# A change to a kernel

A Trainium2 kernel in raw Bass. Each change is traced through the code before it is run; then its result is given, and at the end why.

## The inputs

From the reference program:

~~~python
kernel_name = 'mk_gnn_preln_d4_gnn_r32_6e287a'
~~~

The reference program's inputs, by name, type and shape:

~~~text
x: float32 [3125, 256]
src: int32 [50000]
dst: int32 [50000]
edge_attr_64: float32 [50000, 64]
L0_gnn_W1: float32 [256, 256]
L0_gnn_b1: float32 [256]
L0_gnn_W2: float32 [256, 256]
L0_gnn_att_src: float32 [256]
L0_gnn_att_dst: float32 [256]
L0_gnn_b2: float32 [256]
L1_gnn_W1: float32 [64, 256]
L1_gnn_b1: float32 [256]
L1_gnn_W2: float32 [256, 256]
L1_gnn_b2: float32 [256]
L1_gnn_U1: float32 [512, 256]
L1_gnn_c1: float32 [256]
L1_gnn_U2: float32 [256, 256]
L1_gnn_c2: float32 [256]
L2_gnn_W_msg: float32 [512, 256]
L2_gnn_b_msg: float32 [256]
L2_gnn_W_upd: float32 [512, 256]
L2_gnn_b_upd: float32 [256]
L2_gnn_gamma: float32 [256]
L2_gnn_beta: float32 [256]
L3_gnn_W: float32 [256, 256]
L3_gnn_att_src: float32 [8, 32]
L3_gnn_att_dst: float32 [8, 32]
L3_gnn_bias: float32 [256]
L3_gnn_ln_gamma: float32 [256]
L3_gnn_ln_beta: float32 [256]
~~~

## The kernel

This version passes the check below. Parts that the changes do not touch are left out, as marked.

~~~python
import concourse.bass as bass
from concourse import mybir
from concourse.alu_op_type import AluOpType as ALU
from contextlib import ExitStack, contextmanager
FP32 = mybir.dt.float32
BF16 = mybir.dt.bfloat16
I32 = mybir.dt.int32
ACT = mybir.ActivationFunctionType
X_AXIS = mybir.AxisListType.X
P = 128
N = 3125
E = 50000
D = 256
HEADS = 8
RBF = 64
REAL_TILES = -(-N // P)
NT = REAL_TILES + 1
PAIRS = NT // 2
GROUP = 8
ROUND = 2 * GROUP
STEPS = -(-(E // P + REAL_TILES) // ROUND) * ROUND
# ... lines 22 to 35 left out
TW = D + HEADS
GW = D + 2 * HEADS
# ... lines 38 to 41 left out
class Ordered:
    def __init__(self, engine, semaphore):
        self.engine, self.semaphore, self.base, self.n = engine, semaphore, 0, 0
    def done(self, instruction):
        instruction.then_inc(self.semaphore, 1)
        self.n += 1
        self.engine.wait_ge(self.semaphore, self.base + self.n)
    def start(self, instruction):
        instruction.then_inc(self.semaphore, 1)
        self.n += 1
    @contextmanager
    def loop(self, low, high, per):
        start = self.base + self.n
        with self.engine.Fori(low, high) as it:
            self.base, self.n = start + (it - low) * per, 0
            yield it
            assert self.n == per, (self.n, per)
        self.base, self.n = start + (high - low) * per, 0
def gnn_four_layers(nc, x, src, dst, edge_attr, g1_w, g1_b, g2_w, g2_as, g2_ad, g2_b,
# ... lines 61 to 64 left out
    with ctx:
        def sb(name, shape, dt=FP32):
            return ctx.enter_context(nc.sbuf_tensor(name, shape, dt))
        def sem(name):
            return ctx.enter_context(nc.semaphore(name))
# ... lines 70 to 77 left out
        table_gate = dram("table_gate", (NT * P, D))
        table_msg = dram("table_msg", (NT * P, D))
        table_heads = dram("table_heads", (NT * P, TW))
        X = sb("X", [P, NT, D])
        acc = sb("acc", [P, NT, GW])
        H = sb("H", [P, NT, TW])
        HT = sb("HT", [P, NT, 2, P])
        Q = sb("Q", [P, NT * D])
        G = sb("G", [P, ROUND, GW])
# ... lines 87 to 92 left out
        w_c = sb("w_c", [P, 2, D + 2])
# ... lines 94 to 100 left out
        b_add = sb("b_add", [P, D])
        gam_msg = sb("gam_msg", [P, D])
        gam_heads = sb("gam_heads", [P, D])
# ... lines 104 to 107 left out
        parts_gate = sb("parts_gate", [3, D], BF16)
        ones_bf = sb("ones_bf", [3, P], BF16)
# ... lines 110 to 125 left out
        stats = sb("stats", [P, NT, 6])
        mean2 = sb("mean2", [P, NT])
        gap = sb("gap", [P, NT])
        var = sb("var", [P, NT])
# ... lines 130 to 137 left out
        banks = [PS[:, i, :] for i in range(8)]
# ... lines 139 to 170 left out
        G_b = [G[:, 0:GROUP, :], G[:, GROUP:ROUND, :], G_more[:, 0:GROUP, :], G_more[:, GROUP:ROUND, :]]
# ... lines 172 to 178 left out
        hidden = [Q[:, 2048 + b * 1024:3072 + b * 1024].rearrange("p (h e) -> p h e", h=2) for b in range(2)]
# ... lines 180 to 183 left out
        pads_set = sem("pads_set")
        consts = sem("consts")
        x_in = sem("x_in")
        edges_in = sem("edges_in")
        weights_in = sem("weights_in")
        rbf_copied = sem("rbf_copied")
        codes = sem("codes")
        codes_T = sem("codes_T")
        hist_oh = sem("hist_oh")
        hist_mm = sem("hist_mm")
        hist_add = sem("hist_add")
        counts = sem("counts")
        totals = sem("totals")
        deg_ready = sem("deg_ready")
        dinv_ready = sem("dinv_ready")
        tiles_known = sem("tiles_known")
        steps_known = sem("steps_known")
        steps_out = sem("steps_out")
        steps_in = sem("steps_in")
        shift_ready = sem("shift_ready")
        shifted = sem("shifted")
        slots_copied = sem("slots_copied")
        slots_ready = sem("slots_ready")
        seg_ready = sem("seg_ready")
        seg_T = sem("seg_T")
        seg_rows_ready = sem("seg_rows_ready")
        seg_stored = sem("seg_stored")
        seg_back = sem("seg_back")
        reset_ready = sem("reset_ready")
        reset_stored = sem("reset_stored")
        first_T = sem("first_T")
        first_ready = sem("first_ready")
        pe_go = sem("pe_go")
        dve_seq = sem("dve_seq")
# ... lines 218 to 223 stand in the diff
                if after is not None:
                    self.made = after.made
                    self.totals = {k: totals.get(k, 0) + after.totals.get(k, 0) for k in totals | after.totals}
            def __call__(self, what):
                if what not in self.made:
                    self.made[what] = sem(f"{self.name}_{what}")
                return self.made[what]
            def at(self, what, count):
                return self(what), self.totals.get(what, 0) + count
        norm = {"var": 1, "std": 1, "rstd": 1}
        pair_wise = {"tr": 4 * PAIRS, "ht": PAIRS, "mm": 4 * PAIRS, "row": NT, "stored": 16 * PAIRS}
        n0 = Phase("n0")
        n1 = Phase("n1", n0, norm | {"h": NT, "tr": 4 * PAIRS, "mm": 4 * PAIRS, "out": NT, "stored": 16 * PAIRS})
        n2 = Phase("n2", n1, pair_wise | {"agg": NT, "nd": NT})
        n3 = Phase("n3", n2, norm | {"h": NT, "tr": 4 * PAIRS, "ht": PAIRS, "xrow": NT, "stored": 16 * PAIRS})
# ... lines 239 to 245 stand in the diff
        four = {f"rows{b}": 16 * 4 * ROUNDS for b in range(4)}
        four |= {"idx_ready": 4 * ROUNDS, "onehot": STEPS, "mm": STEPS, "added": STEPS}
        g2 = Phase("g2", g0, four)
        g3 = Phase("g3", g2, four)
        eight = {f"rows{b}": 16 * GROUP * TURNS for b in range(LIVE)} | {f"reset{b}": 16 * ROUNDS for b in range(2)}
        eight |= {k: STEPS for k in ("onehot", "mm", "added", "oh_tr", "ad_mm", "as_tr")}
        eight |= {k: 2 * ROUNDS for k in ("idx_ready", "ad_copy", "small", "rho_in", "rho_ex", "rho", "rho_mm", "rescale")}
        eight |= {k: 4 * ROUNDS for k in ("oh_evac", "scan", "ex")}
        eight |= {"max_tr": (GROUP + 1) * 2 * ROUNDS}
        g4 = Phase("g4", g1, eight)
        REST = 16 * (2 + 1 + 1 + 7 + 1 + 2 + 1 + 3)
        gate = Phase("gate")
        prep = Phase("prep")
        def step_values(engine_type, row, start, count, top):
            return nc.values_load_multi_w_load_instructions(step_row[0:1, row, bass.ds(start, count)],
                                                            engines=[engine_type], min_val=0, max_val=top,
                                                            skip_runtime_bounds_check_because=
                                                            "the step table is worked out on the chip within its bounds")[1]
        def rounds(engine, body, count):
            body(0, True, False)
            with engine.Fori(1, count - 1) as it:
                body(it, False, False)
            body(count - 1, False, True)
# ... lines 269 to 280 stand in the diff
            seq.done(nc.vector.scalar_tensor_tensor(out=var[:, :], in0=var[:, :], scalar=1.0 / D, in1=gap[:, :],
                                                    op0=ALU.mult, op1=ALU.add))
            nc.vector.tensor_scalar(var[:, :], var[:, :], EPS, None, ALU.add).then_inc(ph("var"), 1)
            seq.engine.wait_ge(*ph.at("std", 1))
            seq.done(nc.vector.reciprocal(rstd[:, :], nmr[:, :]))
            nc.vector.scalar_tensor_tensor(out=nmr[:, :], in0=mean2[:, :], scalar=-0.5, in1=rstd[:, :],
                                           op0=ALU.mult, op1=ALU.mult).then_inc(ph("rstd"), 1)
        def norm_sqrt(act, ph):
            act.wait_ge(*ph.at("var", 1))
            nc.scalar.activation(nmr[:, :], var[:, :], ACT.Sqrt).then_inc(ph("std"), 1)
        def norm_relu_rows(act, ph):
            def pair(it, first_pair):
                for k in range(2):
                    if not first_pair:
                        act.wait_ge(*ph.at("tr", 4 * it - 2 + 2 * k))
                    t = 2 * it + k
                    nc.scalar.activation(rows[:, k:k + 1, :], X[:, bass.ds(t, 1), :], ACT.Relu,
                                         bias=nmr[:, bass.ds(t, 1)], scale=rstd[:, bass.ds(t, 1)]).then_inc(ph("h"), 1)
            act.wait_ge(*ph.at("rstd", 1))
            pair(0, True)
            with act.Fori(1, PAIRS) as it:
                pair(it, False)
        @block.sync
        def _(sp):
# ... lines 305 to 313 left out
            sp.dma_start(X[:, 0:N // P, :], x[0:full, :].rearrange("(t p) d -> p t d", p=P)).then_inc(x_in, 16)
            sp.dma_start(X[0:N - full, N // P, :], x[full:N, :]).then_inc(x_in, 16)
# ... lines 316 to 320 left out
            sp.dma_start(w_c[:, :, 0:D], blocks(g2_w)).then_inc(prep("w_in"), 16)
            sp.dma_start(w_heads[:, :, 0:D], blocks(a_w)).then_inc(prep("w_in"), 16)
            for i, v in enumerate((g2_as, g2_ad, a_as.rearrange("h c -> (h c)"), a_ad.rearrange("h c -> (h c)"))):
                sp.dma_start(att_vec[:, i, :], everywhere(v)).then_inc(prep("w_in"), 16)
# ... lines 325 to 345 left out
            def store_rows(ph, ready, table, rows_t, width):
                with sp.Fori(0, PAIRS) as it:
                    sp.wait_ge(*ph.at(ready, 2 * it + 2))
                    sp.dma_start(table[bass.ds(it * 2 * P, 2 * P), :].rearrange("(t p) d -> p t d", p=P),
                                 rows_t[:, bass.ds(2 * it, 2), 0:width]).then_inc(ph("stored"), 16)
            store_rows(n0, "out", table_gcn, acc, D)
            sp.wait_ge(*n0.at("mm", 4 * PAIRS))
            sp.dma_start(w_b[:, :, :], blocks(e_u2)).then_inc(rest, 16)
            sp.wait_ge(prep("gate_parts"), 1)
            for i in range(3):
                sp.dma_start(parts_gate[i:i + 1, :], part_gate[:, i, :]).then_inc(rest, 16)
# ... lines 357 to 359 left out
            sp.dma_start(slot_rows[1:STEPS * P + 1].rearrange("(q p e) -> p q e", p=ROWS, e=P), seg_rows).then_inc(seg_stored, 16)
            sp.dma_start(slot_rows[0:1].rearrange("(o e) -> o e", o=1), edge_pad[:, 0:1]).then_inc(seg_stored, 16)
            sp.wait_ge(seg_stored, 32)
            sp.dma_start(prev_rows, slot_rows[0:STEPS * P].rearrange("(q p e) -> p q e", p=ROWS, e=P)).then_inc(seg_back, 16)
            sp.wait_ge(reset_ready, 1)
            sp.dma_start(reset_rows[0:STEPS * P].rearrange("(q p e) -> p q e", p=ROWS, e=P), prev_rows).then_inc(reset_stored, 16)
            sp.dma_start(reset_rows[STEPS * P:STEPS * P + P].rearrange("(o e) -> o e", o=1), edge_pad[:, :]).then_inc(reset_stored, 16)
            sp.wait_ge(reset_stored, 32)
            def reset_loads(ph, heads):
                def one(it, b, reused):
                    if reused:
# ... lines 371 to 379 left out
            store_rows(n1, "row", table_gat, H, D + 1)
            reset_loads(g1, 1)
            sp.wait_ge(*n1.at("mm", 4 * PAIRS))
            sp.dma_start(w_c[:, :, 0:D], blocks(e_w2)).then_inc(gate("w_in"), 16)
            store_rows(n2, "xrow", table_gate, H, D)
            sp.wait_ge(rbf_copied, 48)
            def rbf_round(it, first_round):
                e0 = step_values(mybir.EngineType.SP, 1, ROUND * it, ROUND, E)
                for k in range(ROUND):
                    if not first_round:
                        sp.wait_ge(gate("rbf_T"), ROUND * (it - 1) + k + 1)
                    sp.dma_start(rbf_rows[:, k, :], rbf_pad[bass.ds(e0[k], P), :]).then_inc(gate(f"rbf{k // 4}"), 16)
# ... lines 392 to 403 stand in the diff
            full = N // P
            with sp.Fori(0, full // 2) as it:
                sp.wait_ge(*n5.at("xrow", 2 * it + 2))
                sp.dma_start(out[bass.ds(it * 2 * P, 2 * P), :].rearrange("(t p) d -> p t d", p=P),
                             X[:, bass.ds(2 * it, 2), :]).then_inc(out_stored, 16)
            sp.wait_ge(*n5.at("xrow", full + 1))
            sp.dma_start(out[full * P:N, :], X[0:N - full * P, full, :]).then_inc(out_stored, 16)
            sp.wait_ge(out_stored, 16 * (full // 2 + 1))
        @block.gpsimd
        def _(pool):
# ... lines 414 to 416 left out
            pool.memset(X[:, N // P:NT, :], 0.0).then_inc(pads_set, 1)
# ... lines 418 to 420 left out
            pool.memset(ones_bf[:, :], 1.0).then_inc(consts, 1)
            seq.done(pool.memset(ident[:, :], 0.0))
            pool.affine_select(out=ident[:, :], in_=ident[:, :], compare_op=ALU.not_equal, fill=1.0,
                               base=0, pattern=[[-1, P]], channel_multiplier=1).then_inc(consts, 1)
            pool.iota(iota_row[:, :], pattern=[[1, P]], base=0, channel_multiplier=0,
                      allow_small_or_imprecise_dtypes=True).then_inc(consts, 1)
            pool.iota(iota_bf[:, :], pattern=[[1, P]], base=0, channel_multiplier=0,
                      allow_small_or_imprecise_dtypes=True).then_inc(consts, 1)
# ... lines 429 to 436 stand in the diff
                            pool.wait_ge(*ph.at("mm", per * (turns * (it - 1) + b + 1)))
                        pool.tensor_copy(idx[:, b * per:(b + 1) * per],
                                         srcI[:, bass.ds(per * (turns * it + b), per)]).then_inc(ph("idx_ready"), 1)
                        pool.wait_ge(*ph.at("idx_ready", turns * it + b + 1))
                        pool.sem_inc(ph("go"), 1)
                        for k in range(per):
                            pool.indirect_dma_start(
# ... lines 444 to 449 stand in the diff
            fours = [G[:, 4 * q:4 * q + 4, :] for q in range(4)]
# ... lines 451 to 468 stand in the diff
            act.wait_ge(deg_ready, 1)
            nc.scalar.activation(dinv[:, :], tb[:, 2, :], ACT.Sqrt).then_inc(dinv_ready, 1)
            norm_sqrt(act, n0)
            norm_relu_rows(act, n0)
            def evac_transposed(ph, func, first_done=0):
                def pair(it, first_pair, last_pair):
                    if not first_pair:
                        act.wait_ge(*ph.at("mm", 4 * it))
                    act.wait_ge(*ph.at("tr", 4 * it + 4))
                    nc.scalar.activation(HTs.rearrange("p a b c -> p (a b c)"), banks[3], func).then_inc(ph("ht"), 1)
                return pair
            def attention_node_rows(ph, func, heads, rows_of):
                evac = evac_transposed(ph, func)
                def pair(it, first_pair, last_pair):
                    if rows_of is not None:
                        rows_of(it, first_pair)
                    evac(it, first_pair, last_pair)
                    for k in range(2):
                        act.wait_ge(*ph.at("mm", 4 * it + 2 * k + 2))
                        nc.scalar.activation(H[:, bass.ds(2 * it + k, 1), 0:D + heads],
                                             banks[4 + k][:, 0:D + heads].unsqueeze(1), ACT.Copy).then_inc(ph("row"), 1)
                rounds(act, pair, PAIRS)
            def attention_phase(ph, heads):
# ... lines 492 to 504 left out
                def scales(g, b, low, high):
                    for k in range(low, high):
                        nc.scalar.activation(G_b[b][:, k, 0:D], G_b[b][:, k, 0:D], ACT.Identity,
                                             scale=G_b[b][:, k, D:D + 1]).then_inc(ph("act_scaled"), 1)
# ... lines 509 to 530 left out
            def rows_pair(ph, consumed):
                def pair(it, first_pair, last_pair):
                    for k in range(2):
                        if not first_pair:
                            act.wait_ge(*ph.at("tr", 4 * it - 2 + 2 * k))
                            if consumed:
                                act.wait_ge(*ph.at("xrow", 2 * it - 1 + k))
                        t = 2 * it + k
                        nc.scalar.activation(rows[:, k:k + 1, :], X[:, bass.ds(t, 1), :], ACT.Relu,
                                             bias=nmr[:, bass.ds(t, 1)], scale=rstd[:, bass.ds(t, 1)]).then_inc(ph("h"), 1)
                return pair
            def keep_pair(ph):
                def pair(it):
                    act.wait_ge(*ph.at("tr", 4 * it + 4))
                    nc.scalar.activation(HT[:, bass.ds(2 * it, 2), :, :].rearrange("p a b c -> p a (b c)"),
                                         banks[3].rearrange("p (a c) -> p a c", a=2), ACT.Copy).then_inc(ph("ht"), 1)
# ... lines 547 to 649 left out
        def _(pe):
# ... lines 651 to 741 left out
            def attention_phase(ph, heads, scores):
# ... lines 743 to 809 left out
                rounds(pe, turn, TURNS)
            pe.wait_ge(prep("w_ready"), 2)
            node_products(n1, w_c, D + 2, "agg", ("row", "nd"))
            attention_phase(g1, 1, n1.at("nd", NT))
            def n2_pair(it, first_pair, last_pair):
                pe.wait_ge(*n2.at("h", 2 * it + 2))
                if not first_pair:
                    pe.wait_ge(*n2.at("ht", it))
                for k in range(2):
                    for c in range(2):
                        nc.tensor.transpose(banks[3][:, (2 * k + c) * P:(2 * k + c + 1) * P],
                                            rows[:, k, c * P:(c + 1) * P], ident[:, :]).then_inc(n2("tr"), 1)
            rounds(pe, n2_pair, PAIRS)
            pe.wait_ge(prep("rest_in"), REST)
            pe.wait_ge(gate("w_in"), 16)
            def rbf_T(it, q, j, reused):
                pe.wait_ge(gate(f"rbf{q}"), 64 * (it + 1))
                if reused:
                    pe.wait_ge(gate("cols"), j)
                pe.sem_inc(pe_go, 1)
                for k in range(4):
                    nc.tensor.transpose(banks[0][0:RBF, k * P:(k + 1) * P], rbf_rows[:, 4 * q + k, :],
                                        ident[:, :]).then_inc(gate("rbf_T"), 1)
            def hid_mm(j, q, reused):
                pe.wait_ge(gate("cols"), j + 1)
                for h in range(2):
                    if reused:
# ... lines 837 to 852 stand in the diff
            def gate_round(it, first_round, last_round):
                for q in range(4):
                    j = 4 * it + q
                    if not (last_round and q >= 2):
# ... lines 857 to 867 stand in the diff
            for k in range(4):
                scatter(ROUNDS - 1, 12 + k, g2, False)
            def n3_pair(it, first_pair, last_pair):
                pe.wait_ge(*n3.at("agg", it + 1))
                if not first_pair:
                    pe.wait_ge(*n3.at("ht", it))
                for k in range(2):
                    for c in range(2):
                        nc.tensor.transpose(banks[3][:, (2 * k + c) * P:(2 * k + c + 1) * P],
                                            rows[:, k, c * P:(c + 1) * P], ident[:, :]).then_inc(n3("tr"), 1)
                pe.wait_ge(*n3.at("ht", it + 1))
                for h in range(2):
                    if not first_pair:
                        pe.wait_ge(*n3.at("act", 2 * it - 1 + h))
                    for c in range(4):
                        moving = (HT[:, bass.ds(2 * it, 2), c, :] if c < 2 else HTs[:, :, c - 2, :])
                        nc.tensor.matmul(banks[1 + h][:, 0:2 * P], w_a[:, c, h * P:(h + 1) * P], moving,
                                         start=c == 0, stop=c == 3).then_inc(n3("hid"), 1)
                pe.wait_ge(*n3.at("act", 2 * it + 2))
                for k in range(2):
                    if not first_pair:
                        pe.wait_ge(*n3.at("out", 2 * it - 1 + k))
                    for h in range(2):
                        nc.tensor.matmul(banks[4 + k][:, 0:D], upd_T[:, h, k * P:(k + 1) * P], w_b[:, h, :],
                                         start=h == 0, stop=h == 1).then_inc(n3("mm"), 1)
            rounds(pe, n3_pair, PAIRS)
            node_products(n3b, w_msg, 2 * D, "h", ("row", "out"))
            def msg_T(j, q, reused):
                pe.wait_ge(*g3.at("onehot", 4 * j + 4))
                if reused:
                    pe.wait_ge(*g3.at("oh_evac", j))
                for k in range(4):
                    nc.tensor.transpose(banks[2][:, k * P:(k + 1) * P], onehot[:, (4 * q + k) % ROUND, :],
                                        ident[:, :]).then_inc(g3("oh_tr"), 1)
            def msg_q(j, q, tile_of, reused):
                pe.wait_ge(*g3.at("oh_evac", j + 1))
                for k in range(4):
                    if reused and k % 2 == 0:
                        pe.wait_ge(*g3.at("sum", 2 * j - 1 + k // 2))
                    nc.tensor.matmul(banks[k // 2][:, (k % 2) * D:(k % 2 + 1) * D], onehotT_msg[:, 4 * q + k, :],
                                     Q[:, bass.ds(tile_of[4 * q + k] * D, D)], start=True, stop=True).then_inc(g3("qmm"), 1)
            msg_T(0, 0, False)
            def msg_round(it, first_round, last_round):
                tile_of = step_values(mybir.EngineType.PE, 0, ROUND * it, ROUND, NT - 1)
                for q in range(4):
# ... lines 913 to 916 left out
                    if not (first_round and q == 0):
                        back = (q - 1) % 4
# ... lines 919 to 946 left out
        def _(dve):
# ... lines 948 to 1087 left out
            nc.vector.tensor_scalar(prev_rows, seg_rows, -BIG, None, ALU.mult).then_inc(reset_ready, 1)
            dve.wait_ge(first_T, QS)
            nc.vector.tensor_copy(first[:, :], banks[1][:, 0:STEPS]).then_inc(first_ready, 1)
# ... lines 1091 to 1093 left out
            def tiles_of(step0, count):
                return step_values(mybir.EngineType.DVE, 0, step0, count, NT - 1)
            def add_step(ph, step, k, reg, width, very_first):
                dve.wait_ge(*ph.at("mm", step + 1))
                if not very_first:
                    dve.wait_ge(*ph.at("added", step))
                nc.vector.tensor_tensor(acc[:, bass.ds(reg, 1), 0:width], acc[:, bass.ds(reg, 1), 0:width],
                                        banks[4 + k % 2][:, 0:width].unsqueeze(1), ALU.add).then_inc(ph("added"), 1)
            for k in range(ROUND):
                make_onehot(0, k, g0)
            def gcn_round(it, first_round, last_round):
                regs = tiles_of(ROUND * it, ROUND)
                for k in range(ROUND):
                    add_step(g0, ROUND * it + k, k, regs[k], D, first_round and k == 0)
                    if not last_round:
                        make_onehot(it + 1, k, g0)
            rounds(dve, gcn_round, ROUNDS)
            dve.wait_ge(*g0.at("added", STEPS))
            def score_columns(ph, heads, it, k):
                dve.wait_ge(*ph.at("row", 2 * it + k + 1))
                nc.vector.tensor_copy(nd[:, bass.ds(2 * it + k, 1), 0:2 * heads],
                                      banks[4 + k][:, D:D + 2 * heads].unsqueeze(1)).then_inc(ph("nd"), 1)
            dve.wait_ge(prep("rest_in"), REST)
            def n1_pair(it, first_pair, last_pair):
                for k in range(2):
                    if not first_pair:
                        dve.wait_ge(*n1.at("tr", 4 * it - 2 + 2 * k))
                    t = 2 * it + k
                    nc.vector.scalar_tensor_tensor(out=rows[:, k:k + 1, :], in0=acc[:, bass.ds(t, 1), 0:D],
                                                   scalar=dinv[:, bass.ds(t, 1)], in1=b_gcn[:, :].unsqueeze(1),
                                                   op0=ALU.mult, op1=ALU.add).then_inc(n1("agg"), 1)
                for k in range(2):
                    score_columns(n1, 1, it, k)
# ... lines 1127 to 1133 stand in the diff
                ade = att[:, 0:16 * GROUP].rearrange("p (k c) -> p k c", k=GROUP)
                asd, add_ = ade[:, :, 0:heads], ade[:, :, heads:w]
                top = att[:, 128:128 + n].rearrange("p (k h) -> p k h", k=GROUP)
                z = att[:, 192:192 + 3 * n].rearrange("p (a k h) -> p a k h", a=3, k=GROUP)
                zf = att[:, 192:192 + 3 * n]
                expo = att[:, 384:384 + 2 * n].rearrange("p (a k h) -> p a k h", a=2, k=GROUP)
                ex1 = att[:, 512:512 + n].rearrange("p (k h) -> p k h", k=GROUP)
# ... lines 1141 to 1145 left out
                def scans(turn_of, g, b, reused):
# ... lines 1147 to 1149 left out
                    if reused:
# ... lines 1151 to 1158 left out
                def adds(g, b, regs, first_group, last_groups):
# ... lines 1160 to 1212 left out
                def turn(it, first_turn, last_turn):
                    for b in range(LIVE):
# ... lines 1215 to 1220 left out
                        regs = tiles_of(GROUP * g, GROUP)
# ... lines 1222 to 1228 left out
                dve.wait_ge(*ph.at("added", STEPS))
            def attention_end(heads):
# ... lines 1231 to 1233 left out
                seq.done(nc.vector.tensor_tensor(ws, acc[:, :, D + heads:D + 2 * heads],
                                                 lonely[:, :].unsqueeze(2).broadcast_to([P, NT, heads]), ALU.add))
                seq.done(nc.vector.scalar_tensor_tensor(out=dn, in0=acc[:, :, D:D + heads], scalar=1e-16, in1=ws,
                                                        op0=ALU.add, op1=ALU.add))
                seq.done(nc.vector.reciprocal(dn, dn))
                seq.done(nc.vector.tensor_tensor(ws, ws, dn, ALU.mult))
                wide = [P, NT, heads, D // heads]
                seq.done(nc.vector.tensor_tensor(num, num, dn.unsqueeze(3).broadcast_to(wide), ALU.mult))
                seq.done(nc.vector.tensor_tensor(own, own, ws.unsqueeze(3).broadcast_to(wide), ALU.mult))
                seq.done(nc.vector.tensor_tensor(num, num, own, ALU.add))
            def on_tiles(row):
                return row[:, :].unsqueeze(1).broadcast_to([P, NT, D])
            attention_phase(g1, 1)
            attention_end(1)
            seq.done(nc.vector.tensor_tensor(acc[:, :, 0:D], acc[:, :, 0:D], on_tiles(b_gat), ALU.add))
            seq.done(nc.vector.scalar_tensor_tensor(out=X[:, :, :], in0=acc[:, :, 0:D], scalar=0.0, in1=X[:, :, :],
                                                    op0=ALU.max, op1=ALU.add))
            norm_stats(seq, X, n2)
            def n2_pair(it, first_pair, last_pair):
                for k in range(2):
                    t = 2 * it + k
                    dve.wait_ge(*n2.at("h", t + 1))
                    nc.vector.tensor_scalar(H[:, bass.ds(t, 1), 0:D], rows[:, k:k + 1, :], 0.5, None, ALU.mult).then_inc(n2("half"), 1)
                    nc.vector.tensor_tensor(X[:, bass.ds(t, 1), :], X[:, bass.ds(t, 1), :], rows[:, k:k + 1, :],
# ... lines 1258 to 1265 stand in the diff
                    nc.vector.tensor_scalar(onehot[:, kk, :], iota_row[:, :], dloc[:, bass.ds(4 * j + k, 1)], None,
                                            ALU.is_equal).then_inc(ph("onehot"), 1)
            def four_adds(ph, j, back, regs, very_first):
                for k in range(4):
                    add_step(ph, 4 * j + k, k, regs[k], D, very_first and k == 0)
            four_onehots(g2, 0, 0)
            four_onehots(g2, 1, 1)
            def gate_round(it, first_round, last_round):
                for q in range(4):
                    j = 4 * it + q
# ... lines 1276 to 1289 stand in the diff
            def n3_copy(it, first_pair):
# ... lines 1291 to 1297 stand in the diff
                    n3_copy(it + 1, False)
                for k in range(2):
                    t = 2 * it + k
                    dve.wait_ge(*n3.at("mm", 4 * it + 2 * k + 2))
                    nc.vector.tensor_tensor(X[:, bass.ds(t, 1), :], X[:, bass.ds(t, 1), :],
                                            banks[4 + k][:, 0:D].unsqueeze(1), ALU.add).then_inc(n3("out"), 1)
            rounds(dve, n3_pair, PAIRS)
            dve.wait_ge(*n3.at("out", NT))
            norm_stats(seq, X, n3b)
            def n3b_pair(it, first_pair, last_pair):
                for k in range(2):
                    t = 2 * it + k
                    dve.wait_ge(*n3b.at("row", t + 1))
                    nc.vector.tensor_tensor(Q[:, bass.ds(t * D, D)], banks[4 + k][:, D:2 * D], b_msg[:, :],
                                            ALU.add).then_inc(n3b("out"), 1)
                dve.wait_ge(*n3b.at("ht", it + 1))
                nc.vector.tensor_copy(HT[:, bass.ds(2 * it, 2), :, :].rearrange("p a b c -> p a (b c)"),
                                      HTs.rearrange("p a b c -> p a (b c)")).then_inc(n3b("kept"), 1)
# ... lines 1316 to 1324 stand in the diff
                for q in range(4):
                    j = 4 * it + q
                    if not (last_round and q >= 2):
                        four_onehots(g3, j + 2, q + 2)
                    dve.wait_ge(*g3.at(f"rows{q}", 64 * (it + 1)))
                    for k in (0, 2):
                        dve.wait_ge(*g3.at("qmm", 4 * j + k + 2))
                        r = G[:, 4 * q + k:4 * q + k + 2, 0:D]
                        nc.vector.tensor_tensor(r, r, banks[k // 2].rearrange("p (k d) -> p k d", k=2),
                                                ALU.add).then_inc(g3("sum"), 1)
                    if not (first_round and q == 0):
                        regs = tiles_of(4 * j - 4, 4)
                        four_adds(g3, j - 1, 0, regs, first_round and q == 1)
# ... lines 1338 to 1344 stand in the diff
                    dve.wait_ge(*n4.at("tr", 4 * it))
                nc.vector.tensor_copy(G[:, 0:2, 0:D], acc[:, bass.ds(2 * it, 2), 0:D]).then_inc(n4("agg"), 1)
            n4_copy(0, True)
            def n4_pair(it, first_pair, last_pair):
                if not last_pair:
                    n4_copy(it + 1, False)
                for k in range(2):
                    t = 2 * it + k
                    dve.wait_ge(*n4.at("row", t + 1))
                    nc.vector.bn_stats(stats[:, bass.ds(t, 1), :].rearrange("p a c -> p (a c)"),
                                       H[:, bass.ds(t, 1), 0:D].rearrange("p a c -> p (a c)")).then_inc(n4("stats"), 1)
            rounds(dve, n4_pair, PAIRS)
# ... lines 1357 to 1376 stand in the diff
                for k in range(2):
# ... lines 1378 to 1390 stand in the diff
        'L1_gnn_c2', 'L2_gnn_W_msg', 'L2_gnn_b_msg', 'L2_gnn_W_upd', 'L2_gnn_b_upd', 'L2_gnn_gamma', 'L2_gnn_beta',
        'L3_gnn_W', 'L3_gnn_att_src', 'L3_gnn_att_dst', 'L3_gnn_bias', 'L3_gnn_ln_gamma', 'L3_gnn_ln_beta']
def kernel(**inputs):
    import numpy as _np
    import concourse.bacc as _bacc
    from concourse import mybir as _mybir
# ... lines 1397 to 1407 left out
~~~

## The check

Each version is built for the chip and then run in the instruction-level simulator with its race detector on. The run must end, and the outputs must be finite and agree with the reference within bounds. A version can fail by a data race, a semaphore race, a deadlock, NaN or inf, wrong values, a read of memory that it has not written, or a refusal by the build. The simulator fills memory that was never written with NaN and refuses most reads of bytes that still belong to an earlier tile. The race detector takes semaphore waits and drains, with what follows from them, as order. Queue order serves between TensorE's matmuls and transposes, except in the row-tile case below; on another engine it does not order a compute instruction's write after an earlier compute instruction's read, whatever the distance. It also counts as data races, when nothing orders them, two engines on one PSUM bank and 32-partition quadrant, reads included; two matmuls from different row tiles of one tiling mode into one bank and quadrant; and two Pool instructions in which different Q7 cores both read or both write the same 16 partitions, the cores being counted from each operand's start partition. A wait on an engine's compute instruction covers its earlier compute instructions. Most reads of SBUF or PSUM bytes last written under another tensor's name are refused, padding included.

## Change 1, to the kernel above

~~~diff
--- before.py
+++ after.py
@@ -218,6 +218,8 @@
         pool_seq = sem("pool_seq")
         act_seq = sem("act_seq")
         out_stored = sem("out_stored")
+        acc_cleared = sem("acc_cleared")
+        bias_added = sem("bias_added")
         class Phase:
             def __init__(self, name, after=None, totals=None):
                 self.name, self.made, self.totals = name, {}, {}
@@ -239,7 +241,7 @@
         n3b = Phase("n3b", n3, {"agg": PAIRS, "tr": 4 * PAIRS, "ht": PAIRS, "mm": 4 * PAIRS, "out": NT, "w_in": 32})
         n4 = Phase("n4", n3b, norm | pair_wise | {"h": NT, "out": NT})
         n4b = Phase("n4b", n4, norm | {"agg": PAIRS, "tr": 4 * PAIRS, "ht": 2 * PAIRS, "mm": 10 * PAIRS, "row": NT,
-                                       "normed": NT, "w_in": 16})
+                                       "normed": NT, "w_in": 16, "xrow": NT, "gamma": NT})
         n5 = Phase("n5", n4b, norm | pair_wise | {"h": NT, "nd": NT})
         g0 = Phase("g0")
         g1 = Phase("g1")
@@ -269,12 +271,13 @@
         def norm_stats(seq, src_t, ph):
             with seq.loop(0, PAIRS, 2) as it:
                 for k in range(2):
-                    seq.done(nc.vector.bn_stats(stats[:, bass.ds(2 * it + k, 1), :].rearrange("p a c -> p (a c)"),
-                                                src_t[:, bass.ds(2 * it + k, 1), 0:D].rearrange("p a c -> p (a c)")))
+                    seq.start(nc.vector.bn_stats(stats[:, bass.ds(2 * it + k, 1), :].rearrange("p a c -> p (a c)"),
+                                                 src_t[:, bass.ds(2 * it + k, 1), 0:D].rearrange("p a c -> p (a c)")))
+            seq.engine.wait_ge(seq.semaphore, seq.base + seq.n)
             norm_scales(seq, ph)
         def norm_scales(seq, ph):
-            seq.done(nc.vector.tensor_tensor(mean2[:, :], stats[:, :, 1], stats[:, :, 4], ALU.add))
-            seq.done(nc.vector.tensor_tensor(gap[:, :], stats[:, :, 1], stats[:, :, 4], ALU.subtract))
+            seq.start(nc.vector.tensor_tensor(mean2[:, :], stats[:, :, 1], stats[:, :, 4], ALU.add))
+            seq.start(nc.vector.tensor_tensor(gap[:, :], stats[:, :, 1], stats[:, :, 4], ALU.subtract))
             seq.done(nc.vector.tensor_tensor(var[:, :], stats[:, :, 2], stats[:, :, 5], ALU.add))
             seq.done(nc.vector.scalar_tensor_tensor(out=gap[:, :], in0=gap[:, :], scalar=0.25, in1=gap[:, :],
                                                     op0=ALU.mult, op1=ALU.mult))
@@ -392,12 +395,12 @@
             rbf_round(0, True)
             with sp.Fori(1, ROUNDS) as it:
                 rbf_round(it, False)
-            sp.wait_ge(gate("added"), 1)
+            sp.wait_ge(bias_added, NT)
             sp.dma_start(b_add[:, :], everywhere(m_beta)).then_inc(n3("w_in"), 16)
             sp.wait_ge(*n3.at("hid", 8 * PAIRS))
             sp.dma_start(w_a[:, :, :], blocks(m_wu)).then_inc(n3("w_in"), 16)
             store_rows(n3b, "row", table_msg, H, D)
-            sp.wait_ge(*n3b.at("added", 1))
+            sp.wait_ge(bias_added, 2 * NT)
             sp.dma_start(b_add[:, :], everywhere(a_beta)).then_inc(n4("w_in"), 16)
             store_rows(n4b, "row", table_heads, H, TW)
             reset_loads(g4, HEADS)
@@ -429,8 +432,9 @@
             pool.iota(diff[:, :], pattern=[[1, P]], base=0, channel_multiplier=-1,
                       allow_small_or_imprecise_dtypes=True).then_inc(consts, 1)
             pool.iota(step_i[:, :], pattern=[[ROWS, QS]], base=0, channel_multiplier=1).then_inc(consts, 1)
-            def gather_rounds(ph, table, width, per, places):
+            def gather_rounds(ph, table, width, per, places, biased=False):
                 turns = len(places)
+                tiles = NT * per * turns // STEPS
                 def turn(it, first_turn):
                     for b, place in enumerate(places):
                         if not first_turn:
@@ -444,6 +448,10 @@
                                 out=place[:, k, 0:width], out_offset=None, in_=table,
                                 in_offset=bass.IndirectOffsetOnAxis(ap=idx[:, b * per + k:b * per + k + 1], axis=0)
                             ).then_inc(ph(f"rows{b}"), 16)
+                    if biased:
+                        for k in range(tiles):
+                            pool.tensor_tensor(X[:, bass.ds(tiles * it + k, 1), :], X[:, bass.ds(tiles * it + k, 1), :],
+                                               b_add[:, :].unsqueeze(1), ALU.add).then_inc(bias_added, 1)
                 turn(0, True)
                 with pool.Fori(1, STEPS // (per * turns)) as it:
                     turn(it, False)
@@ -451,18 +459,32 @@
             pool.wait_ge(*n0.at("stored", 16 * PAIRS))
             pool.wait_ge(slots_ready, 1)
             gather_rounds(g0, table_gcn, D, 4, fours)
+            pool.wait_ge(*n1.at("agg", NT))
+            pool.memset(acc[:, :, :], 0.0).then_inc(acc_cleared, 1)
             pool.wait_ge(*g0.at("mm", STEPS))
             pool.wait_ge(*n1.at("stored", 16 * PAIRS))
             gather_rounds(g1, table_gat, D + 1, GROUP, G_b)
+            pool.wait_ge(*n2.at("var", 1))
+            pool.memset(acc[:, :, 0:D], 0.0).then_inc(acc_cleared, 1)
             pool.wait_ge(*g1.at("mm", STEPS))
+            pool.wait_ge(*n2.at("xrow", NT))
             pool.wait_ge(*n2.at("stored", 16 * PAIRS))
-            gather_rounds(g2, table_gate, D, 4, fours)
+            pool.wait_ge(prep("rest_in"), REST)
+            gather_rounds(g2, table_gate, D, 4, fours, True)
+            pool.wait_ge(*n3.at("agg", PAIRS))
+            pool.memset(acc[:, :, 0:D], 0.0).then_inc(acc_cleared, 1)
             pool.wait_ge(*g2.at("mm", STEPS))
+            pool.wait_ge(*n3.at("w_in", 32))
+            pool.wait_ge(*n3b.at("h", NT))
             pool.wait_ge(*n3b.at("stored", 16 * PAIRS))
-            gather_rounds(g3, table_msg, D, 4, fours)
+            gather_rounds(g3, table_msg, D, 4, fours, True)
+            pool.wait_ge(*n4.at("agg", PAIRS))
+            pool.memset(acc[:, :, :], 0.0).then_inc(acc_cleared, 1)
             pool.wait_ge(*g3.at("mm", STEPS))
+            pool.wait_ge(*n4.at("w_in", 16))
+            pool.wait_ge(*n4b.at("h", NT))
             pool.wait_ge(*n4b.at("stored", 16 * PAIRS))
-            gather_rounds(g4, table_heads, TW, GROUP, G_b)
+            gather_rounds(g4, table_heads, TW, GROUP, G_b, True)
         @block.scalar
         def _(act):
             seq = Ordered(act, act_seq)
@@ -837,16 +859,14 @@
                         pe.wait_ge(gate("hid"), 2 * j - 1 + h)
                     nc.tensor.matmul(banks[2 + h], w_rbf[:, h * P:(h + 1) * P], rbf_cols[q % 2],
                                      start=True, stop=True).then_inc(gate("hid_mm"), 1)
-            def gate_mm(j, q, reused):
-                pe.wait_ge(gate("hid"), 2 * j + 2)
-                for k in range(4):
-                    if reused or k >= 2:
-                        pe.wait_ge(gate("gate"), 4 * j + k - 1)
-                    for h in range(2):
-                        nc.tensor.matmul(banks[6 + k % 2][:, 0:D], hidden[q % 2][:, h, k * P:(k + 1) * P],
-                                         w_c[:, h, 0:D], start=h == 0, stop=False)
-                    nc.tensor.matmul(banks[6 + k % 2][:, 0:D], ones_bf[:, :], parts_gate[:, :],
-                                     start=False, stop=True).then_inc(gate("gate_mm"), 1)
+            def gate_mm(j, q, k, reused):
+                if reused or k >= 2:
+                    pe.wait_ge(gate("gate"), 4 * j + k - 1)
+                for h in range(2):
+                    nc.tensor.matmul(banks[6 + k % 2][:, 0:D], hidden[q % 2][:, h, k * P:(k + 1) * P],
+                                     w_c[:, h, 0:D], start=h == 0, stop=False)
+                nc.tensor.matmul(banks[6 + k % 2][:, 0:D], ones_bf[:, :], parts_gate[:, :],
+                                 start=False, stop=True).then_inc(gate("gate_mm"), 1)
             rbf_T(0, 0, 0, False)
             rbf_T(0, 1, 1, True)
             hid_mm(0, 0, False)
@@ -857,11 +877,13 @@
                         rbf_T(it + (q + 2) // 4, (q + 2) % 4, j + 2, True)
                     if not (last_round and q == 3):
                         hid_mm(j + 1, q + 1, True)
-                    gate_mm(j, q, not (first_round and q == 0))
-                    if not (first_round and q == 0):
-                        back = (q - 1) % 4
-                        pe.wait_ge(gate("gated"), 4 * j)
-                        for k in range(4):
+                    pe.wait_ge(gate("hid"), 2 * j + 2)
+                    for k in range(4):
+                        gate_mm(j, q, k, not (first_round and q == 0))
+                        if not (first_round and q == 0):
+                            back = (q - 1) % 4
+                            if k == 0:
+                                pe.wait_ge(gate("gated"), 4 * j)
                             scatter(it if q else it - 1, 4 * back + k, g2, first_round and q == 1)
             rounds(pe, gate_round, ROUNDS)
             pe.wait_ge(gate("gated"), STEPS)
@@ -1127,7 +1149,7 @@
             rounds(dve, n1_pair, PAIRS)
             dve.wait_ge(*n1.at("agg", NT))
             dve.wait_ge(*n1.at("nd", NT))
-            seq.done(nc.vector.memset(acc[:, :, :], 0.0))
+            dve.wait_ge(acc_cleared, 1)
             def attention_phase(ph, heads):
                 w = 2 * heads
                 n = heads * GROUP
@@ -1258,8 +1280,7 @@
                                             ALU.add).then_inc(n2("xrow"), 1)
             rounds(dve, n2_pair, PAIRS)
             dve.wait_ge(*n2.at("xrow", NT))
-            nc.vector.tensor_tensor(X[:, :, :], X[:, :, :], on_tiles(b_add), ALU.add).then_inc(gate("added"), 1)
-            seq.done(nc.vector.memset(acc[:, :, 0:D], 0.0))
+            dve.wait_ge(acc_cleared, 2)
             def four_onehots(ph, j, q):
                 for k in range(4):
                     kk = (4 * q + k) % ROUND
@@ -1276,14 +1297,15 @@
                     if not (last_round and q >= 2):
                         four_onehots(g2, j + 2, q + 2)
                     dve.wait_ge(*g2.at(f"rows{q}", 64 * (it + 1)))
+                    if not (first_round and q == 0):
+                        regs = tiles_of(4 * j - 4, 4)
                     for k in range(4):
                         dve.wait_ge(gate("gate"), 4 * j + k + 1)
                         r = G[:, 4 * q + k, 0:D]
                         nc.vector.scalar_tensor_tensor(out=r, in0=gates[q % 2][:, k, :], scalar=1.0, in1=r,
                                                        op0=ALU.add, op1=ALU.mult).then_inc(gate("gated"), 1)
-                    if not (first_round and q == 0):
-                        regs = tiles_of(4 * j - 4, 4)
-                        four_adds(g2, j - 1, 0, regs, first_round and q == 1)
+                        if not (first_round and q == 0):
+                            add_step(g2, 4 * j - 4 + k, k, regs[k], D, first_round and q == 1 and k == 0)
             rounds(dve, gate_round, ROUNDS)
             four_adds(g2, STEPS // 4 - 1, 0, tiles_of(STEPS - 4, 4), False)
             dve.wait_ge(*g2.at("added", STEPS))
@@ -1291,7 +1313,7 @@
                 if not first_pair:
                     dve.wait_ge(*n3.at("tr", 4 * it))
                 nc.vector.tensor_copy(rows[:, :, :], acc[:, bass.ds(2 * it, 2), 0:D]).then_inc(n3("agg"), 1)
-            dve.wait_ge(gate("added"), 1)
+            dve.wait_ge(bias_added, NT)
             n3_copy(0, True)
             def n3_pair(it, first_pair, last_pair):
                 if not last_pair:
@@ -1316,9 +1338,7 @@
             rounds(dve, n3b_pair, PAIRS)
             dve.wait_ge(*n3b.at("out", NT))
             dve.wait_ge(*n3b.at("kept", PAIRS))
-            dve.wait_ge(*n3.at("w_in", 32))
-            nc.vector.tensor_tensor(X[:, :, :], X[:, :, :], on_tiles(b_add), ALU.add).then_inc(n3b("added"), 1)
-            seq.done(nc.vector.memset(acc[:, :, 0:D], 0.0))
+            dve.wait_ge(acc_cleared, 3)
             four_onehots(g3, 0, 0)
             four_onehots(g3, 1, 1)
             def msg_round(it, first_round, last_round):
@@ -1338,7 +1358,7 @@
             rounds(dve, msg_round, ROUNDS)
             four_adds(g3, STEPS // 4 - 1, 0, tiles_of(STEPS - 4, 4), False)
             dve.wait_ge(*g3.at("added", STEPS))
-            dve.wait_ge(*n3b.at("added", 1))
+            dve.wait_ge(bias_added, 2 * NT)
             dve.wait_ge(*g3.at("mm", STEPS))
             def n4_copy(it, first_pair):
                 if not first_pair:
@@ -1357,20 +1377,23 @@
             dve.wait_ge(*n4.at("stats", NT))
             norm_scales(seq, n4)
             def scaled_add(ph, t_in):
-                with seq.loop(0, PAIRS, 4) as it:
+                gamma = (gam_msg if ph is n4 else gam_heads)[:, :].unsqueeze(1)
+                def add_(t):
+                    nc.vector.tensor_tensor(X[:, bass.ds(t, 1), :], X[:, bass.ds(t, 1), :],
+                                            t_in[:, bass.ds(t, 1), 0:D], ALU.add).then_inc(ph("xrow"), 1)
+                def pair(it, first_pair, last_pair):
                     for k in range(2):
                         t = 2 * it + k
                         dve.wait_ge(*ph.at("normed", t + 1))
-                        seq.done(nc.vector.tensor_tensor(t_in[:, bass.ds(t, 1), 0:D], t_in[:, bass.ds(t, 1), 0:D],
-                                                         (gam_msg if ph is n4 else gam_heads)[:, :].unsqueeze(1), ALU.mult))
-                        if ph is n4:
-                            seq.done(nc.vector.tensor_tensor(X[:, bass.ds(t, 1), :], X[:, bass.ds(t, 1), :],
-                                                             t_in[:, bass.ds(t, 1), 0:D], ALU.add))
-                        else:
-                            ins = nc.vector.tensor_tensor(X[:, bass.ds(t, 1), :], X[:, bass.ds(t, 1), :],
-                                                          t_in[:, bass.ds(t, 1), 0:D], ALU.add)
-                            seq.done(ins)
-                            dve.sem_inc(ph("xrow"), 1)
+                        nc.vector.tensor_tensor(t_in[:, bass.ds(t, 1), 0:D], t_in[:, bass.ds(t, 1), 0:D],
+                                                gamma, ALU.mult).then_inc(ph("gamma"), 1)
+                        if not (first_pair and k == 0):
+                            dve.wait_ge(*ph.at("gamma", t))
+                            add_(t - 1)
+                rounds(dve, pair, PAIRS)
+                dve.wait_ge(*ph.at("gamma", NT))
+                add_(NT - 1)
+                dve.wait_ge(*ph.at("xrow", NT))
             scaled_add(n4, H)
             norm_stats(seq, X, n4b)
             def n4b_pair(it, first_pair, last_pair):
@@ -1378,13 +1401,12 @@
                     score_columns(n4b, HEADS, it, k)
             rounds(dve, n4b_pair, PAIRS)
             dve.wait_ge(*n4b.at("nd", NT))
-            dve.wait_ge(*n4.at("w_in", 16))
-            seq.done(nc.vector.tensor_tensor(X[:, :, :], X[:, :, :], on_tiles(b_add), ALU.add))
-            seq.done(nc.vector.memset(acc[:, :, :], 0.0))
+            dve.wait_ge(acc_cleared, 4)
             attention_phase(g4, HEADS)
             attention_end(HEADS)
             seq.done(nc.vector.tensor_tensor(acc[:, :, 0:D], acc[:, :, 0:D], on_tiles(b_heads), ALU.add))
             norm_stats(seq, acc, n5)
+            dve.wait_ge(bias_added, 3 * NT)
             scaled_add(n5, acc)
 _INS = ['x', 'src', 'dst', 'edge_attr_64', 'L0_gnn_W1', 'L0_gnn_b1', 'L0_gnn_W2', 'L0_gnn_att_src', 'L0_gnn_att_dst',
         'L0_gnn_b2', 'L1_gnn_W1', 'L1_gnn_b1', 'L1_gnn_W2', 'L1_gnn_b2', 'L1_gnn_U1', 'L1_gnn_c1', 'L1_gnn_U2',
~~~

### Trace

1. The diff, in order.
 - Two new semaphores, `acc_cleared` and `bias_added`.
 - The `n4b` totals gain `"xrow": NT, "gamma": NT`.
 - `norm_stats`/`norm_scales`: `done` becomes `start` for `bn_stats`, `mean2` and `gap`, with one wait after the loop (buffers `stats`, `mean2`, `gap`, semaphore `dve_seq`).
 - SP: reloads of `b_add` wait on `bias_added` NT and 2·NT.
 - `gather_rounds`: with `biased`, Pool adds `b_add` to tiles of `X`.
 - Pool: four memsets of `acc`, plus new waits before g2, g3 and g4.
 - PE gate phase: `gate_mm` for one k, interleaved with `scatter` (banks 6/7 and the scatter banks).
 - DVE: memsets and bias adds replaced by waits; gate adds interleaved per k (banks 4/5).
 - `scaled_add`: the mult counts `gamma`, the add is one tile behind and counts `xrow`.

2. Constants. N=3125 gives REAL_TILES 25, NT 26, PAIRS 13. E//P=390, so 415 rounds up to STEPS 416, or 26 rounds of 16. For g2/g3, `tiles = NT * per * turns // STEPS` = 26·16/416 = 1, over 26 turns: tiles 0..25. For g4 it is 26·32/416 = 2, over 13 turns: 0,1 first, 12,13 at it=6, 24,25 last. Each phase gives exactly 26 increments, so thresholds 26, 52 and 78 match.

3. Do the shared Phase counts hold? `Phase(name, after, totals)` takes the counts made in `after`. `xrow`: n2 makes 26, so n4's base is 26 and n4 ends at 52. The new n4b entry makes n5's base 52. The output store at it=0 waits 54, tiles 0 and 1 of n5; for tile 24 it waits 52+25=77. `gamma`: n4 counts 1..26, n5 counts 27..52. The n2 waits on `xrow` stop at 26 and precede `stored`, hence n4. The counts hold.

4. `norm_stats`: 26 `bn_stats` write disjoint columns of `stats`, two per trip, and `assert self.n == per` sees 2. Afterwards `base` is start+26 and `n` is 0, so the wait covers all. `mean2` and `gap` only read `stats`; `var` is `done`, whose wait covers the two earlier increments before `gap` is squared in place. Could the write of `mean2` overrun the earlier norm's read in the `rstd` instruction? Later DVE waits such as n2 `xrow` or n3 `out` cover earlier DVE instructions. Closed.

5. First memset: `pool.wait_ge(*n1.at("agg", NT))`. The readers of `acc` are the `table_gcn` store, waited on through n0 `stored`, and n1's `scalar_tensor_tensor`, which counts `agg`. All g0 adds were waited on by DVE before n1. DVE then waits `acc_cleared` 1 before attention. Ordered both ways.

6. Second memset waits n2 `var`. `attention_end` and the update of `X` from `acc` are each `seq.done` before `norm_stats(seq, X, n2)`, so `var` is later than all visible reads. The `var` base is 1 from n0, so the wait is for 2. Columns D and up are not read by g2. DVE waits 2 before g2 adds.

7. Third memset: n3 `agg` has base 26 (n1), so it waits 39, after all 13 `n3_copy`. Fourth: base 39, waits 52, after all 13 `n4_copy`; it clears all GW columns, which g4 needs. DVE waits 3 and 4 before adding. Whether an omitted view aliases `acc` is not printed.

8. Bias in g2: does anything still use `X`? n2's DVE add waits `h` for that tile, so ACT's read is done, then counts `xrow`; Pool waits `xrow` NT. `b_add` is covered by the `rest_in` wait, as the removed DVE add was. DVE's next access to `X` is in n3 after `dve.wait_ge(bias_added, NT)`. SP overwrites `b_add` only after the same 26.

9. Bias in g3: Pool waits n3 `w_in` 32 (both reloads) and n3b `h` NT, so ACT's reads are finished; the DVE `bn_stats` reads precede `var`, hence `h`. DVE waits 2·NT before n4. In g4 Pool waits n4 `w_in` 16, base 32, so 48. Can that count be mixed with the first 32? The third load is issued only after `bias_added` 52, and Pool started those adds after seeing 32. No mixing. `X` in n5 is touched after 3·NT.

10. Legality on Pool: `X[:, ds, :]` and `b_add[:, :].unsqueeze(1)` are [128,1,256] fp32 in SBUF, all from partition 0. The Trainium skill bars GpSimd from PSUM; core k keeps its 16 partitions in each operand, so no cross-core read arises. The memsets too are in SBUF. Port contention with DVE costs time only.

11. Does the Pool queue close a cycle? After g0's gathers it waits n1 `agg`, which needs DVE and PE and gathers already issued. After g1, n2 `var` is likewise. SP issues every RBF round before waiting 26, so g2 can finish; `b_add` and, after n3 `hid`, `w_a` then load, giving `w_in` 32. In g3, SP waits 52 while no printed g3 step needs SP. n4b is stored only afterwards, and Pool waits for it then. No cycle.

12. Gate interleave, j=1. PE: `gate_mm` k=0 waits gate 4·1−1=3, freeing bank 6; then `gated` 4; scatter step 0. DVE: gate 5, gated 5, add step 0 after mm 1. PE k=1: gate 4, bank 7, scatter step 1. PE k=2: gate 5, which ACT makes from k=0's product; its scatter needs bank 4 released by step 0's add, which DVE reaches after gated 5. Could DVE be held by PE's k=2? Its add of step 0 needs only mm 1, already issued. No cycle. The omitted scatter body presumably waits on adds by step, and the order of steps is unchanged.

13. Middle, j=50: scatters 196..199, adds 4j−4+k = 196..199, banks 4+k%2 agreeing with `add_step` before. `four_onehots` for j+2 needs group j−2, scattered in PE's iteration j−1. Last, j=103: steps 408..411, then the tail does 412..415 on both sides. The first add is q==1, k==0 of the first round, matching `very_first`. `gated` 4j is waited on at k=0 and covers all four rows; DVE meanwhile writes a different quarter of `G`. The accumulating triple in bank 6 or 7 remains unbroken; scatter enters only after `stop=True`.

14. `scaled_add`: t=0 mult only; t=1 mult, wait gamma 1, add tile 0; it=6,k=0: t=12, wait 12, add 11; end: wait 26, add 25. Each add sees its own mult finished. Then `xrow` NT is waited on before `norm_stats(seq, X, n4b)` reads `X`, and that also finishes reads of `H` before n4b rewrites it. Output stores see `xrow` attached to the add itself. This closes.

15. Removed `gate("added")` and `n3b("added")` have no remaining printed wait; the replacements are at the same places in SP and DVE. Semaphores net one more.

16. No fault is found. The riskiest new access is Pool's in-place add on `X` during gathers; it closes by `n2.at("xrow", NT)`, the `h` NT waits and DVE's `bias_added` waits. The remaining risk lies in omitted views of `acc` and the omitted scatter body. The forecast is a pass.

Verdict before the run: it passes the check (chance of passing: 85 in 100).

### Result

The version passed the check.

## Why change 1 passed

A near version deadlocked:

~~~text
DeadlockException: Deadlock detected!
simulate(): machine quiescent with 36 timeline(s) still parked — deadlock:
  core 0 I-14521: parked on SemWait { wait: SyncWait { sync_type: semaphore, id: 218, ant_name: Some("n4_gamma"), wait_mode: sem_ge_imm, wait_value: Some(27), wait_reg: None }, receive_overhead_ns: 7 }
  core 0 I-1545: parked on SemWait { wait: SyncWait { sync_type: semaphore, id: 174, ant_name: Some("n3b_h"), wait_mode: sem_ge_imm, wait_value: Some(104), wait_reg: None }, receive_overhead_ns: 8 }
[cut]
~~~

From that version to this one:

~~~diff
--- before.py
+++ after.py
@@ -240,7 +240,7 @@
         n3 = Phase("n3", n2, norm | {"h": NT, "tr": 4 * PAIRS, "ht": PAIRS, "xrow": NT, "stored": 16 * PAIRS})
         n3b = Phase("n3b", n3, {"agg": PAIRS, "tr": 4 * PAIRS, "ht": PAIRS, "mm": 4 * PAIRS, "out": NT, "w_in": 32})
-        n4 = Phase("n4", n3b, norm | pair_wise | {"h": NT, "out": NT, "xrow": NT, "gamma": NT})
+        n4 = Phase("n4", n3b, norm | pair_wise | {"h": NT, "out": NT})
         n4b = Phase("n4b", n4, norm | {"agg": PAIRS, "tr": 4 * PAIRS, "ht": 2 * PAIRS, "mm": 10 * PAIRS, "row": NT,
-                                       "normed": NT, "w_in": 16})
+                                       "normed": NT, "w_in": 16, "xrow": NT, "gamma": NT})
         n5 = Phase("n5", n4b, norm | pair_wise | {"h": NT, "nd": NT})
         g0 = Phase("g0")
~~~

The easiest place to break is a semaphore's starting count. By the code, `Phase(name, after, totals)` takes what was counted in `after`, and `at` returns `self.totals.get(what, 0) + count`. A count made during n4 therefore belongs in the `n4b` entry, as the passing line `"normed": NT, "w_in": 16, "xrow": NT, "gamma": NT` has it. In n4 `gamma` starts at 0 and the first wait, at t=1, asks for 1. `xrow` starts at 26 from n2. n5 then starts `gamma` at 26 and `xrow` at 52.

The near version put both names in the `n4` entry, as if n3b had made them. n4's first `ph.at("gamma", t)` then asked for 26+1=27, while only the two mults of t=0 and t=1 had been issued, so the count could not pass 2. The message shows exactly `n4_gamma` with `wait_value` 27.

The other printed wait, `n3b_h` at 104, is likely Pool's `pool.wait_ge(*n4b.at("h", NT))`: 78 from n0, n2 and n3b plus 26. It follows from the first, because n4b's `h` comes after `scaled_add(n4, H)`. The deciding rule is the code's; the message confirms it.

The moved bias adds hold by Pool's `xrow` and `h` waits and DVE's `bias_added` waits.

The trace in hindsight. The forecast was right. Step 3 decided it: it placed n4's `gamma` at 1..26, n5's at 27..52, and `xrow` at bases 26 and 52; the near version got the two bases of n4 wrong, and those of n5 came out the same. Step 14 gave the first wait as gamma 1, where the near version asked 27. Step 12 guessed at the left-out scatter body ("presumably waits on adds by step") and took ACT as the maker of `gate`, also unprinted. Step 7 left open whether an omitted view aliases `acc`. The pass shows that the left-out scatter body and any view of `acc` make no fault in the simulator's check; it does not show which engine makes `gate`, and nothing was run on a chip.

To carry over. When a change adds a counted semaphore to a chain of phases whose constructor takes the preceding phase's counts, compute the first wait value in each phase and compare it with the increments made by then.
